# A change to a kernel

A Trainium2 kernel in raw Bass. Each change is traced through the code before it is run; then its result is given, and at the end why.

## The inputs

From the reference program:

~~~python
kernel_name = 'mk_gnn_resnorm_d1_gnn_r8_fce729'
_drawn_inputs = setup_inputs
def setup_inputs(seed: int=0):
    np.random.seed(seed)
    _w = jnp.asarray
    def _rec_inputs():
        import jax
        import jax.numpy as jnp
        _gk = jax.random.key(seed)
        x = -8.776e-05 + 1 * jax.random.normal(jax.random.fold_in(_gk, 1), (6250, 512), jnp.float32)
        _s = jax.random.randint(jax.random.fold_in(_gk, 2), (50000,), 0, 6250, jnp.int32)
        _d = jax.random.randint(jax.random.fold_in(_gk, 3), (50000,), 0, 6250, jnp.int32)
        _loop = jnp.arange(6250, dtype=jnp.int32)
        src = jnp.concatenate([_s, _d, _loop])
        dst = jnp.concatenate([_d, _s, _loop])
        _o = jnp.argsort(dst, stable=True)
        src = src[_o]
        dst = dst[_o]
        return (x, src, dst)
    x, src, dst = _rec_inputs()
    def _L0_gnn_setup():
        import jax, jax.numpy as jnp
        import numpy as np
        N_NODES = 1250
        N_EDGES = 20000
        D_IN = 512
        D_HID = 512
        D_OUT = 512
        def _gcn_norm(edge_index, n_nodes):
            loop = jnp.arange(n_nodes, dtype=edge_index.dtype)
            src = jnp.concatenate([edge_index[0], loop])
            dst = jnp.concatenate([edge_index[1], loop])
            deg = jax.ops.segment_sum(jnp.ones_like(dst, dtype=jnp.float32), dst, num_segments=n_nodes)
            dinv = jnp.where(deg > 0, jax.lax.rsqrt(jnp.maximum(deg, 1.0)), 0.0)
            norm = dinv[src] * dinv[dst]
            return (src, dst, norm)
        def _gcn_conv(x, W, b, src, dst, norm, n_nodes):
            xw = x @ W
            msg = xw[src] * norm[:, None]
            out = jax.ops.segment_sum(msg, dst, num_segments=n_nodes)
            return out + b
        key = jax.random.key(seed)
        ks = jax.random.split(key, 8)
        x = jax.random.normal(ks[0], (N_NODES, D_IN), dtype=jnp.float32)
        edge_index = jax.random.randint(ks[1], (2, N_EDGES), 0, N_NODES, dtype=jnp.int64)
        def glorot(k, fan_in, fan_out):
            s = jnp.sqrt(6.0 / (fan_in + fan_out))
            return jax.random.uniform(k, (fan_in, fan_out), dtype=jnp.float32, minval=-s, maxval=s)
        W1 = glorot(ks[2], D_IN, D_HID)
        W2 = glorot(ks[3], D_HID, D_OUT)
        W3 = glorot(ks[4], D_OUT, D_OUT)
        b1 = jnp.zeros((D_HID,), jnp.float32)
        b2 = jnp.zeros((D_OUT,), jnp.float32)
        b3 = jnp.zeros((D_OUT,), jnp.float32)
        return {'x': x, 'edge_index': edge_index, 'W1': W1, 'b1': b1, 'W2': W2, 'b2': b2, 'W3': W3, 'b3': b3}
    _L0_gnn_all = _L0_gnn_setup()
    _L0_gnn_in = {k: v for k, v in _L0_gnn_all.items() if k in ('W1', 'b1', 'W2', 'b2', 'W3', 'b3')}
    del _L0_gnn_all
    return {'x': x, 'src': src, 'dst': dst, 'L0_gnn_W1': _L0_gnn_in['W1'], 'L0_gnn_b1': _L0_gnn_in['b1'], 'L0_gnn_W2': _L0_gnn_in['W2'], 'L0_gnn_b2': _L0_gnn_in['b2'], 'L0_gnn_W3': _L0_gnn_in['W3'], 'L0_gnn_b3': _L0_gnn_in['b3']}
def setup_inputs(seed=0):
    import zlib
    import numpy as np
    out = dict(_drawn_inputs(seed))
    spreads = {'L0_gnn_b1': (0.0, 0.1), 'L0_gnn_b2': (0.0, 0.1), 'L0_gnn_b3': (0.0, 0.1)}
    factors = {}
    for name, (base, spread) in spreads.items():
        noise = np.random.default_rng([zlib.crc32(name.encode()), seed]).standard_normal(out[name].shape)
        drawn = base * np.exp(spread * noise) if base else spread * noise
        out[name] = jnp.asarray(drawn.astype(out[name].dtype))
    for name, factor in factors.items():
        out[name] = (out[name] * factor).astype(out[name].dtype)
    return out
~~~

## The kernel

This version passes the check below. Parts that the changes do not touch are left out, as marked.

~~~python
from contextlib import ExitStack
import concourse.bass as bass
from concourse import mybir
F32 = mybir.dt.float32
I32 = mybir.dt.int32
F32R = mybir.dt.float32r
BF16 = mybir.dt.bfloat16
U8 = mybir.dt.uint8
ALU = mybir.AluOpType
ACT = mybir.ActivationFunctionType
AX = mybir.AxisListType
P = 128
EPS = 1e-5
LAYERS = 3
CPQ = 4
QUADS = 4
CPS = CPQ * QUADS
LPG = 8
CPW = 3
CPG = CPW * CPQ
# ... lines 21 to 27 stand in the diff
Y0_SLOTS = 4
A0_SLOTS = 4
WIDE0_SLOTS = 2
BOUNDARY = 3
FIRST_SOURCE = 20
BLOCK = 4
YSLOTS = 8
ASLOTS = 5
WIDE_SLOTS = 5
WINDOW = 5
WIN_EDGES = 128
# ... lines 39 to 51 left out
def gcn_three_layers_resnorm(nc, x, src, dst, W1, b1, W2, b2, W3, b3, out):
# ... lines 53 to 55 left out
    TILES = -(-N // P)
# ... lines 57 to 86 left out
    DENSE_GROUPS, EARLY_GROUPS = dense_groups(DENSE), dense_groups(EARLY_DENSE)
# ... lines 88 to 92 left out
    DENSE_CHUNKS = group_chunk(DENSE_GROUPS) + DENSE
# ... lines 94 to 97 left out
    GROUP = [(layer, own) for layer in range(LAYERS) for own in range(FIRST[layer], GROUPS)]
    QUAD = [(g, a) for g, (layer, own) in enumerate(GROUP) for a in range(CPW) if quad_chunks(own, a)]
    ALL_GROUPS = len(GROUP)
    ALL_QUADS = len(QUAD)
    GROUP_AT = [sum(layer < l for layer, own in GROUP) for l in range(LAYERS + 1)]
    QUAD_AT = [sum(GROUP[g][0] < l for g, a in QUAD) for l in range(LAYERS + 1)]
    QUADS_TO = [sum(h <= g for h, a in QUAD) for g in range(ALL_GROUPS)]
    LAYER_QUADS = [QUAD_AT[l + 1] - QUAD_AT[l] for l in range(LAYERS)]
    DENSE_QUADS = LAYER_QUADS[1]
    BLOCKS = (TILES - 1) // BLOCK + 1
    UNITS = BLOCKS * DENSE
    WPT = -(-P // (HALVES * WINDOW))
    WINDOWS = DENSE * WPT
# ... lines 111 to 116 stand in the diff
    WIDTH = TILES * WINDOW
    HALF = WIDTH // 2
    IOTA = HALF + P
    HOT = WIDTH + WIDTH % 2
    HALF_AT = 256
    TILES_UP = 1 << (TILES - 1).bit_length()
    WIN_AT = 11
    WIN_PACE = 4
# ... lines 125 to 132 left out
    UNITS_TO = [0, DENSE_QUADS - 6, DENSE_QUADS - LAST_WINDOW]
    LAST_TO = DENSE_QUADS - 3
# ... lines 135 to 138 left out
    def block_of(b):
        return [0] if b == 0 else list(range(BLOCK * (b - 1) + 1, BLOCK * b + 1))
    def source(k):
        return (FIRST_SOURCE + k) % TILES
    def unit_quads(layer):
        last = DENSE if layer == LAYERS - 1 else 0
        inner = UNITS - DENSE - last
        return ([-1] * DENSE + [UNITS_FROM + (UNITS_TO[layer] - UNITS_FROM) * k // inner for k in range(inner)]
                + [UNITS_TO[layer] + (LAST_TO - UNITS_TO[layer]) * k // DENSE for k in range(last)])
    UNIT_QUAD = [unit_quads(layer) for layer in range(LAYERS)]
    def load_quads(quads):
        at = [-1] * (BLOCK + 1)
        for b in range(2, BLOCKS):
            free = max(0, quads[(b - 1) * DENSE - 1] + 1)
            at += [free + (quads[b * DENSE] - 3 - free) * k // BLOCK for k in range(BLOCK)]
        return at
    LOAD_QUAD = [load_quads(quads) for quads in UNIT_QUAD]
    SPLIT_QUAD = [[-1, 0, 0, 1, 1] + [q + 2 for q in quads[BLOCK + 1:]] for quads in LOAD_QUAD]
# ... lines 157 to 169 left out
    def units_at(layer, q):
        return [u for u in range(UNITS) if UNIT_QUAD[layer][u] == q]
    def splits_at(layer, q):
        return [k for k in range(TILES) if SPLIT_QUAD[layer][k] == q]
    def first_quad(layer, own):
        return QUAD.index((GROUP.index((layer, own)), 0)) - QUAD_AT[layer]
    def finish_quads(layer):
        if layer > 0:
            sparse = [(first_quad(layer, LAST_GROUP[t] + 1), 0, t) for t in range(DENSE, LOOP_TILES)]
            return sorted(sparse + [(UNIT_QUAD[layer][UNITS - DENSE + t] + 1, 1, t) for t in range(DENSE)])
# ... lines 180 to 194 left out
    def window_bank(w):
        return DENSE_BANKS[w % 2] if w < EARLY_WINDOWS else BUILD_BANK
# ... lines 197 to 199 left out
    def resident(layer, k):
        return k == 0 or source(k) >= DENSE and SPLIT_QUAD[layer][k] < touch_quad(layer, source(k))
# ... lines 202 to 206 left out
    def residual_quads():
        due = {t: at for at, late, t in FINISH[LAYERS - 1]}
        left, found = set(range(TILES)), []
        for j in range(TILES):
            q = RES_FROM + j * (UNITS_TO[LAYERS - 1] - RES_FROM) // TILES
            t = min((t for t in left if residual_split(t) < q), key=lambda t: (t == TILES - 1, due.get(t, DENSE_QUADS), t))
# ... lines 213 to 216 left out
    assert RESIDUAL[-1][1] == TILES - 1 and all(q < at for q, t in RESIDUAL for at, late, u in FINISH[LAYERS - 1] if u == t)
# ... lines 218 to 237 left out
    PAIR_REACH = CPW * P + WIDE
    FAR = SHARE + PAIR_REACH - LINE
    LAST_ROWS = len(quad_chunks(GROUPS - 1, 0)) * WIDE
    assert CPS * N == EDGES and TILES * P - N < P
    assert SPARE * N <= EDGES * P and E == EDGES + N and EDGES % N == 0
    assert D == 512 and LIST_STEPS % 2 == 0 and LAST < P and TAIL_EDGES and CHUNKS <= COLS
    assert (TILES - 1) % X_BATCH == 0 and FULL_BLOCKS + 1 == ROW_BLOCKS == LINE_BLOCKS
# ... lines 245 to 252 stand in the diff
    assert all(q < LAYER_QUADS[layer] for layer in range(LAYERS) for q, late, t in FINISH[layer])
    assert all(abs(a[0] - b[0]) > 1 for a, b in zip(FINISH[0], FINISH[0][1:])) and len(pair_of(0)) == PAIR and Y0_SLOTS == 2 * PAIR
    assert all(len(windows_at(q)) <= WIDE0_SLOTS for q in UNIT0_QUAD) and REST_AT + 2 < UNITS0_FROM and (TILES - 1) % PAIR == 0
    assert all(SPLIT0_QUAD[b] < UNIT0_QUAD[b * EARLY_DENSE] for b in range(PAIRS0))
    assert 0 < EARLY_GROUPS and group_chunk(EARLY_GROUPS + BOUNDARY) >= EARLY_DENSE * (EDGES // N + 1) + BOUNDARY * CPW
    assert FAR > 0 and (P - 2) * SHARE + SHARE + PAIR_REACH <= E and LAST_SHARE < LINE
    lines_dram = nc.dram_tensor("lines_dram", [P * LINE, 1], I32, kind="Internal").ap()
    a_dram = nc.dram_tensor("a_dram", [DENSE * P, TILES * P], U8, kind="Internal").ap()
    y_dram = [nc.dram_tensor(f"y{l}_dram", [TILES * P, D], F32, kind="Internal").ap() for l in range(LAYERS)]
    with ExitStack() as ctx:
# ... lines 263 to 277 left out
        ident = sb("ident", [P, P], F32)
        ones = sb("ones", [P, P], F32)
# ... lines 280 to 294 left out
        deg = sb("deg", [P, 3, TILES], F32)
        ln = sb("ln", [P, 24], F32)
        with ExitStack() as shared:
            def first(name, shape, dt):
                return shared.enter_context(nc.sbuf_tensor(name, shape, dt))
            row_sb = first("row_sb", [P, D], F32)
            y0_words = first("y0_words", [P, 4, D], F32)
            onehot = first("onehot", [P, STORE_QUADS, CPQ, P], F32)
            ring = first("ring", [P, RING, D], F32)
            w2_sb = first("w2_sb", [P, FB, D], F32)
            w123 = first("w123", [P, FB, D], F32)
            bias = first("bias", [P, LAYERS, D], F32)
# ... lines 307 to 319 left out
        assert RING - RING_QUADS * CPQ == 2 * (YSLOTS - 4) and WIDE_SLOTS == FB + 1
# ... lines 321 to 333 left out
        def places(chunks, width):
            return carve(2 * chunks * width // 2).bitcast(BF16).rearrange("p (b c n) -> p b c n", b=2, c=chunks)
# ... lines 336 to 351 left out
        assert cut[0] <= CPS * D
        counts = tmp[0:LOW, COLS:COLS + LIST_GROUPS * MIDS]
        assert LIST_GROUPS * MIDS <= 2 * COLS
# ... lines 355 to 357 left out
        assert 2 * P + 2 * TILES + 3 <= D and LIST_GROUPS <= P
# ... lines 359 to 370 left out
        assert cut[0] <= CPS * D
# ... lines 372 to 376 left out
        assert b_at + 4 * D <= STORE_QUADS * CPQ * P
        near_src = small[:, 0:LINE].bitcast(I32)
        far_dst = small[:, LINE:LINE + FAR].bitcast(I32)
        assert LINE + FAR <= b_at
# ... lines 381 to 385 left out
        assert CHUNKS + GROUPS <= COLS
# ... lines 387 to 393 left out
        assert slots_at <= b_at
        def cutter(rows, words):
            used_words = [0]
            def cut_words(n):
                used_words[0] += n
                assert used_words[0] <= words
                return rows[:, used_words[0] - n:used_words[0]]
            return cut_words
        a_words = BLOCK * P // 4
# ... lines 403 to 416 left out
        assert CHUNKS + PAIR * P // 4 <= COLS
        inv_sum, eps_sum = deg[:, 1, :], deg[:, 2, :]
        assert len(y_rows) == len(y_parts) == YSLOTS and ASLOTS * a_words + y_words <= spare_words
        cut_extra, cut_spare = cutter(extra, extra_words), cutter(spare, spare_words)
        tile_words = TILES * P // 4
        a_words_all = cut_extra(2 * tile_words)
        a_tiles = [a_words_all[:, k * tile_words:(k + 1) * tile_words].bitcast(U8) for k in range(2)]
        v_hot = cut_extra(HOTS * HALVES * HALF_AT // 2).bitcast(BF16).rearrange("p (b h n) -> p b h n", b=HOTS, h=HALVES)
        lo_hot = cut_spare(HOTS * HALVES * P // 2).bitcast(BF16).rearrange("p (b h n) -> p b h n", b=HOTS, h=HALVES)
        v_cols = cut_spare(WIN_PARTS)
        lo_cols = cut_spare(WIN_PARTS)
        v_iota = cut_spare(IOTA // 2).bitcast(BF16)
        cut_tile = cutter(a_words_all, 2 * tile_words)
        win_dst = w2_sb[:, 2:4, :].rearrange("p k n -> p (k n)")[:, 0:WIN_BLOCKS * (WIN_EDGES + 1)].bitcast(I32).rearrange("p (b e) -> p b e", b=WIN_BLOCKS)
        win_src = cut_tile(WIN_BLOCKS * WIN_EDGES).bitcast(I32).rearrange("p (b e) -> p b e", b=WIN_BLOCKS)
        dst_win = win_dst.bitcast(F32)
# ... lines 433 to 441 stand in the diff
        a0_slots += [cut_spare(PAIR * P // 4).bitcast(U8)]
        assert len(a0_slots) == A0_SLOTS and len(y0_low) == Y0_SLOTS and WIDE0_SLOTS * PAIR * P == D
        spare_rows = w1_sb.rearrange("p k n -> p (k n)")
        moving, sign = (spare_rows[:, k * LINE:(k + 1) * LINE].bitcast(I32) for k in range(2))
        owner = spare_rows[:, 0:LINE_BLOCKS * P * PAIRS]
        line_from = kept[:, :, :].rearrange("p k n -> p (k n)").bitcast(F32)
        packed = kept[:, :, :].rearrange("p k n -> p (k n)")[:, 0:LINE]
        ends = bias[:, 0:2, :].rearrange("p l n -> p (l n)")[:, 0:LINE].bitcast(I32)
        assert LINE <= b_at and 2 * LINE <= FB * D and LINE <= 2 * D and LINE_BLOCKS * P * PAIRS <= 2 * COLS
        dst_keep = wT[:, 2:4, :].rearrange("p k n -> p (k n)")[:, 0:LIST_CHUNKS]
        dst_off = w23[:, 3, 0:CPS]
        ps = ctx.enter_context(nc.psum_tensor("ps", [P, 8, 512], F32))
        ORDER_BANK, TURN_BANK, PRODUCT_BANK, DEG_BANK = 4, 4, 5, 7
        LAST_TURN_BANK, LAST_PRODUCT_BANK = 6, 2
        LIST_BANK, OWNER_BANK, HIGH_BANK = 2, 7, 0
        X_BANK, BIAS_BANK, IOTA_BANK = 4, 5, 7
        GROUP_BANK, PLACE_BANK = 4, 2
        SLOT_AT, FIRST_AT = 3 * P, 3 * P
# ... lines 460 to 465 stand in the diff
        iota_spread = sem("iota_spread")
        bias_spread = sem("bias_spread")
        x_spread = sem("x_spread")
        pads_ready = sem("pads_ready")
        line_consts = sem("line_consts")
        near_loaded = sem("near_loaded")
        owner_ready = sem("owner_ready")
        line_found = sem("line_found")
# ... lines 474 to 542 left out
        win_summed = sem("win_summed")
# ... lines 544 to 546 left out
        win_turned = sem("win_turned")
        win_columns = sem("win_columns")
# ... lines 549 to 554 left out
        y_loaded = [sem(f"y_loaded{k}") for k in range(YSLOTS)]
# ... lines 556 to 593 left out
        def closes_layer(n):
            return n + 1 in QUAD_AT
        def chunks_of(n):
            g, a = QUAD[n]
            return quad_chunks(own_of(g), a)
        def loads_of(k, layer, tile):
            return sum((TILES * (m - 1) + j) % YSLOTS == k for m in range(1, layer + 1) for j in LOADED[m] if m < layer or j <= tile)
        def loads0_of(slot, k):
            return sum(j % Y0_SLOTS == slot for j in LOADED0 if j <= k)
        def units_before(layer, b):
            return (layer - 1) * UNITS + b * DENSE
        def slot_users(layer, tile):
            return units_before(layer, BLOCK_OF[tile - YSLOTS] + 1) if tile >= YSLOTS else units_before(layer, 0)
# ... lines 607 to 621 left out
        def _(sp):
# ... lines 623 to 631 left out
            def load_rows(near, edges, width, first):
                for a, rows in NEAR_PARTS:
                    sp.dma_start(near[a:a + rows, 0:width],
                                 bass.AP(edges.tensor, a * SHARE + first, [[SHARE, rows], [1, width]])).then_inc(near_loaded, 16)
            def load_near(near, edges, width):
                load_rows(near, edges, width, 0)
# ... lines 638 to 689 left out
            def load_a0(u):
# ... lines 691 to 696 left out
                width = P * len(pair_of(b))
                sp.dma_start(a0_slots[u % A0_SLOTS][:, 0:width],
                             a_dram[P * t:P * (t + 1), P * source0(PAIR * b):P * source0(PAIR * b) + width]).then_inc(a0_loaded[u % A0_SLOTS], 16)
# ... lines 700 to 711 left out
            def store_a(q):
                for t in range(DENSE):
# ... lines 714 to 716 left out
            def load_a(layer, u):
                b, t = divmod(u, DENSE)
                n = units_before(layer, 0) + u
                first, width = P * source(block_of(b)[0]), P * len(block_of(b))
                if n >= ASLOTS:
                    sp.wait_ge(a_ready, n - ASLOTS + 1)
                sp.dma_start(a_slots[n % ASLOTS][:, 0:width],
                             a_dram[P * t:P * (t + 1), first:first + width]).then_inc(a_loaded[n % ASLOTS], 16)
            def load_y(layer, tile):
# ... lines 726 to 728 left out
                sp.dma_start(y_rows[n % YSLOTS][:, 1, :], node_rows(y_dram[layer], source(tile), 0, P)).then_inc(y_loaded[n % YSLOTS], 16)
# ... lines 730 to 752 left out
            def start_dense(layer):
                if layer == 1:
                    for k in range(2):
                        sp.wait_ge(a_stored[k], 16 * ((DENSE + 1 - k) // 2))
# ... lines 757 to 824 left out
        def _(pool):
# ... lines 826 to 830 left out
            pool.memset(ident[:, :], 0.0).then_inc(consts_ready, 1)
            pool.memset(ones[:, :], 1.0).then_inc(consts_ready, 1)
            pool.wait_ge(consts_ready, 2)
            pool.affine_select(out=ident[:, :], in_=ident[:, :], compare_op=ALU.not_equal, fill=1.0, base=0,
# ... lines 835 to 837 left out
            for row, by, width, base, down in rows:
                pool.iota(row, [[by, width]], base=base, channel_multiplier=down,
# ... lines 840 to 842 left out
            for row, by, width, base, down in rows:
                pool.iota(row, [[by, width]], base=base, channel_multiplier=down,
# ... lines 845 to 858 left out
            def window_consts():
                pool.iota(count_iota, [[1, IOTA]], base=-HALF, channel_multiplier=0,
                          allow_small_or_imprecise_dtypes=True).then_inc(win_consts, 1)
                pool.iota(before_win.rearrange("p (t k) -> p t k", k=PARTS_PER_TILE), [[0, BEFORE_TILES], [WINDOW, PARTS_PER_TILE]], base=0,
                          channel_multiplier=0, allow_small_or_imprecise_dtypes=True).then_inc(win_consts, 1)
            def gather_windows():
                pool.wait_ge(win_found, 1)
                for b in range(WIN_BLOCKS):
                    for rows, edges, width in ((win_dst, dst, WIN_EDGES + 1), (win_src, src, WIN_EDGES)):
                        pool.indirect_dma_start(rows[:, b, 0:width], None, bass.AP(edges.tensor, 0, [[1, E], [1, 1]]),
                                                bass.IndirectOffsetOnAxis(ap=win_idx[:, b:b + 1], axis=0)).then_inc(win_loaded, 16)
            def gather_quad(n):
                layer = layer_of(QUAD[n][0])
                if n in QUAD_AT:
# ... lines 873 to 916 left out
        def _(pe):
            def turn_list(rows, at):
                for b in range(ROW_BLOCKS):
                    mm = pe.transpose(turned[:, at + b * P:at + (b + 1) * P], rows[:, b * P:(b + 1) * P], ident[:, :])
# ... lines 921 to 926 left out
            pe.matmul(ps[:, GROUP_BANK, 0:LIST_GROUPS], ones[0:1, :], firsts, start=True, stop=True)
            pe.matmul(ps[0:LIST_GROUPS, GROUP_BANK, LIST_GROUPS:LIST_GROUPS + 1], firsts, ones[0:1, 0:1],
# ... lines 929 to 942 left out
            def merge_counts():
                pe.wait_ge(counts_copied, 1)
                for m in range(MIDS):
                    mm = pe.transpose(ps[0:LIST_GROUPS, GROUP_BANK, 256 + m * LOW:256 + (m + 1) * LOW],
                                      counts[:, m:LIST_GROUPS * MIDS:MIDS], ident[0:LOW, 0:LOW])
# ... lines 948 to 954 left out
            def count_any(j, buf, first, last):
                pe.wait_ge(any_places, j + 1)
                for k in range(CPS):
                    mm = pe.matmul(ps[:, DEG_BANK, 0:TILES], any_lo_hot[:, buf, k, :], any_hi_hot[:, buf, k, :],
                                   start=(first and k == 0), stop=(last and k == CPS - 1), skip_group_check=True)
# ... lines 960 to 967 left out
            def turn_weight(w, j):
                bank = weight_bank(0)
                for i in range(FB):
                    mm = pe.transpose(bank[:, i * P:(i + 1) * P], w[:, i, j * P:(j + 1) * P], ident[:, :])
# ... lines 972 to 977 left out
            def spread_bias(l):
                bank = weight_bank(0)
                for k in range(FB):
                    mm = pe.matmul(bank[:, k * P:(k + 1) * P], b_row[0:1, l, k * P:(k + 1) * P], ones[0:1, :],
# ... lines 982 to 1008 left out
            pe.matmul(ps[0:1, ORDER_BANK, 0:1], broken[:, 9:10], ones[:, 0:1], start=True, stop=True).then_inc(order_summed, 1)
            def turn_lines():
                pe.wait_ge(lines_ready, 1)
                for b in range(LINE_BLOCKS):
                    pe.transpose(turned[:, LIST_BANK * 512 + b * P:LIST_BANK * 512 + (b + 1) * P], lines_f[:, b * P:(b + 1) * P], ident[:, :])
                for b in range(LINE_BLOCKS):
                    mm = pe.matmul(turned[0:1, HIGH_BANK * 512 + b * P:HIGH_BANK * 512 + (b + 1) * P], hi_f[:, b:b + 1], ident[:, :],
# ... lines 1016 to 1018 left out
                pe.matmul(ps[:, GROUP_BANK, 0:WINDOWS_USED], ones[0:1, :], lo_f[0:1, OFFSET:CHUNKS:CPW],
                          start=True, stop=True).then_inc(low_spread, 1)
                for k in range(CPQ):
                    mm = pe.matmul(ps[k * WIDE:(k + 1) * WIDE, IOTA_BANK, SLOT_AT:SLOT_AT + GROUPS], ones[0:1, 0:WIDE],
# ... lines 1023 to 1026 left out
                pe.matmul(ps[:, GROUP_BANK, FIRST_AT:FIRST_AT + BOUNDARY], ones[0:1, :], first_tiles[0:1, :],
                          start=True, stop=True).then_inc(first_spread, 1)
            def sum_quad(n):
                r, (g, a) = n % RING_QUADS, QUAD[n]
                layer = layer_of(g)
                opens, closes = a == 0, n + 1 == QUADS_TO[g]
                pe.wait_ge(hot_ready, n + 1)
                if opens and g >= BANKS:
                    pe.wait_ge(slots_split, g - BANKS + 1)
                if not closes_layer(n):
                    pe.wait_ge(gathered[r], landed(n))
                for k in range(len(chunks_of(n))):
                    if closes_layer(n):
                        pe.wait_ge(last_gathered[k], 16 * (layer + 1))
                    mm = pe.matmul(ps[k * WIDE:(k + 1) * WIDE, g % BANKS, :], wide_hot[:, r, k, :], ring[:, r * CPQ + k, :],
                                   start=opens, stop=closes, tile_position=(0, k * WIDE), skip_group_check=True)
                mm.then_inc(summed, 1)
            def place_group(g):
                own = own_of(g)
                rows = LAST_ROWS if own == GROUPS - 1 else P
                pe.wait_ge(place_ready, g + 1)
                pe.wait_ge(slots_split, g + 1)
                if g > 0:
                    pe.wait_ge(added, 2 * g)
                pe.matmul(ps[:, PLACE_BANK, :], place_hot[0:rows, g % 2, :], slots_high[0:rows, :], start=True, stop=False)
                pe.matmul(ps[:, PLACE_BANK, :], place_hot[0:rows, g % 2, :], slots_low[0:rows, :],
                          start=False, stop=True).then_inc(placed, 1)
            def turn_done_tile(t):
# ... lines 1055 to 1063 left out
                for k in range(FB):
                    mm = pe.transpose(ps[:, TURN_BANK, k * P:(k + 1) * P], acc[:, D * t + k * P:D * t + (k + 1) * P], ident[:, :])
                mm.then_inc(tile_turned, 1)
            def turn_tile(t):
# ... lines 1068 to 1070 left out
                for k in range(FB):
                    mm = pe.transpose(ps[:, TURN_BANK, k * P:(k + 1) * P], row_sb[:, k * P:(k + 1) * P], ident[:, :])
# ... lines 1073 to 1076 left out
                    pe.wait_ge(h_ready, t)
                for k in range(FB):
                    mm = pe.matmul(ps[:, bank, :], turned_sb[:, k * P:(k + 1) * P], w123[:, k, :],
                                   start=(k == 0), stop=(k == FB - 1))
                mm.then_inc(tile_multiplied, 1)
            def sum_starts():
                pe.wait_ge(win_masks, 1)
                pe.wait_ge(w_copied, W_STEPS)
# ... lines 1085 to 1097 stand in the diff
                if w > EARLY_WINDOWS:
                    pe.wait_ge(win_kept, w)
                elif w > 1:
                    pe.wait_ge(win_kept, w - 1)
                for h in range(HALVES):
                    mm = pe.matmul(ps[:, window_bank(w), HALF_AT * h:HALF_AT * h + WIDTH], lo_hot[:, w % HOTS, h, :],
                                   v_hot[:, w % HOTS, h, 0:WIDTH], start=True, stop=True)
                mm.then_inc(win_built, 1)
# ... lines 1106 to 1112 left out
            def dense0_unit(u):
                b, t = divmod(u, EARLY_DENSE)
                bank = DENSE_BANKS[u % 2]
# ... lines 1116 to 1128 left out
            def dense_unit(layer, u):
                b, t = divmod(u, DENSE)
                n = units_before(layer, 0) + u
                bank = UNIT_BANKS[n % len(UNIT_BANKS)]
                if t == 0:
                    pe.wait_ge(split_ready, TILES * (layer - 1) + block_of(b)[-1] + 1)
                pe.wait_ge(a_ready, n + 1)
                if n >= len(UNIT_BANKS):
                    pe.wait_ge(dense_added, n - len(UNIT_BANKS) + 1)
                tiles = block_of(b)
                for k, tile in enumerate(tiles):
                    for part in range(2):
                        mm = pe.matmul(ps[:, bank, :], wide_slots[n % WIDE_SLOTS][:, P * k:P * (k + 1)],
                                       y_parts[(TILES * (layer - 1) + tile) % YSLOTS][:, part, :],
                                       start=(k == 0 and part == 0), stop=(k == len(tiles) - 1 and part == 1))
                mm.then_inc(dense_done, 1)
# ... lines 1145 to 1157 stand in the diff
                    windows, units = windows_at(q), units0_at(q)
                    sum_quad(q)
                    for w in windows[:1]:
                        build_window(w)
                    if a == 0 and q > 0:
                        place_group(g - 1)
                    if not units:
                        for w in windows[1:2]:
# ... lines 1166 to 1177 left out
            def last_tile(layer):
                place_group(GROUP_AT[layer + 1] - 1)
# ... lines 1180 to 1183 left out
                for k in range(FB):
                    mm = pe.transpose(ps[:, LAST_TURN_BANK, k * P:(k + 1) * P], tile_of(TILES - 1)[:, k * P:(k + 1) * P], ident[:, :])
# ... lines 1186 to 1233 left out
        def _(act):
# ... lines 1235 to 1252 left out
            def root():
                act.wait_ge(deg_ready, 1)
                act.activation(deg[:, 1, :], deg[:, 0, :], ACT.Sqrt).then_inc(sqrt_done, 1)
# ... lines 1256 to 1302 left out
            def keep_windows(windows):
                for w in windows:
# ... lines 1305 to 1308 left out
                    counted = ps[:, window_bank(w), :].rearrange("p (h c) -> p h c", h=HALVES)[:, :, 0:WIDTH].rearrange("p h (s n) -> p h s n", n=WINDOW)
                    a_rows = a_tiles[t % 2].rearrange("p (s n) -> p s n", n=P)
                    node = HALVES * WINDOW * k
                    if k < WPT - 1:
                        act.copy(a_rows[:, :, node:node + HALVES * WINDOW].rearrange("p s (h n) -> p h s n", h=HALVES), counted
                                 ).then_inc(win_kept, 1)
                    else:
                        act.copy(a_rows[:, :, node:node + WINDOW], counted[:, 0, :, :])
                        act.copy(a_rows[:, :, node + WINDOW:P], counted[:, 1, :, 0:LAST_NODES]).then_inc(win_kept, 1)
            def high_part(layer, tile):
                n = TILES * (layer - 1) + tile
                if tile in LOADED[layer]:
                    act.wait_ge(y_loaded[n % YSLOTS], 16 * loads_of(n % YSLOTS, layer, tile))
                if slot_users(layer, tile) > 0:
                    act.wait_ge(dense_done, slot_users(layer, tile))
                act.copy(y_parts[n % YSLOTS][:, 0, :],
                         y_rows[n % YSLOTS][:, 1, :] if tile in LOADED[layer] else tile_of(source(tile))).then_inc(high_ready, 1)
# ... lines 1326 to 1331 left out
            def widen_a0(u):
                width = P * len(pair_of(u // EARLY_DENSE))
# ... lines 1334 to 1336 left out
                act.copy(wide0[:, u % WIDE0_SLOTS, 0:width], a0_slots[u % A0_SLOTS][:, 0:width]).then_inc(a0_ready, 1)
            def widen_a(layer, u):
                n = units_before(layer, 0) + u
                width = P * len(block_of(u // DENSE))
# ... lines 1341 to 1343 left out
                act.copy(wide_slots[n % WIDE_SLOTS][:, 0:width], a_slots[n % ASLOTS][:, 0:width]).then_inc(a_ready, 1)
            def dense_layer(layer):
                if layer == 1:
                    for k in range(2):
                        act.wait_ge(a_stored[k], 16 * ((DENSE + 1 - k) // 2))
                    act.wait_ge(tile_multiplied, TILES)
                high_part(layer, 0)
                for u in units_at(layer, -1):
                    widen_a(layer, u)
                for q in range(DENSE_QUADS):
                    g = QUAD[QUAD_AT[layer] + q][0]
                    for tile in splits_at(layer, q):
                        high_part(layer, tile)
                    for u in units_at(layer, q + 1):
# ... lines 1358 to 1361 left out
                    if QUAD_AT[layer] + q + 1 == QUADS_TO[g]:
# ... lines 1363 to 1370 left out
                if layer == LAYERS - 1:
                    for t in finished_at(layer, DENSE_QUADS - 1)[-1:]:
                        root_turn(TURN_OF[layer][t])
            def first_layer():
                for q in range(LAYER_QUADS[0]):
                    g = QUAD[q][0]
# ... lines 1377 to 1429 left out
        def _(dve):
# ... lines 1431 to 1449 left out
            dve.scalar_tensor_tensor(out=owner, in0=line_from, scalar=share[:, 2:3], in1=owner,
                                     op0=ALU.is_lt, op1=ALU.mult).then_inc(owner_ready, 1)
# ... lines 1452 to 1500 left out
            def check_ends():
                link(dve.tensor_tensor(near_src, near_src, ends, ALU.mult))
# ... lines 1503 to 1515 left out
            def check_rest():
                lead = near_at[:, :]
                mark(dve.scalar_tensor_tensor(out=lead, in0=near_dst[:, 0:SHARE:NEAR], scalar=-float(E // N), in1=lead,
                                              op0=ALU.mult, op1=ALU.add))
# ... lines 1520 to 1525 left out
                mark(dve.tensor_scalar(broken[:, 2:3], broken[:, 2:3], -float(P - 1), None, ALU.add))
                mark(dve.tensor_scalar(broken[:, 6:7], broken[:, 10:11], -float(WIDE - 1), None, ALU.add))
                mark(dve.tensor_scalar(broken[:, 8:9], broken[:, 8:9], -1.0, float(WINDOW), ALU.mult, ALU.add))
                mark(dve.tensor_scalar(broken[:, 7:8], used[:, DENSE_CHUNKS - 1:DENSE_CHUNKS], -float(P * DENSE - 1), None, ALU.add))
                mark(dve.tensor_scalar(broken[:, 12:13], used[:, EARLY_CHUNKS - 1:EARLY_CHUNKS], -float(P * EARLY_DENSE - 1), None, ALU.add))
                mark(dve.tensor_scalar(broken[:, 3:4], broken[:, 3:4], -float(MOST_ENDS), None, ALU.add))
                mark(dve.tensor_scalar(broken[:, 4:5], broken[:, 4:5], -float(MOST_NEAR), None, ALU.add))
                mark(dve.tensor_tensor(broken[:, 5:6], broken[:, 5:6], share[:, 0:1], ALU.mult))
                caught_up()
                mark(dve.tensor_tensor(broken[:, 7:8], broken[:, 7:8], broken[:, 12:13], ALU.max))
                link(dve.tensor_scalar(broken[:, 13:14], broken[:, 13:14], -1.0, float(2 * NEAR - 1 - AHEAD - SPARE), ALU.mult, ALU.add))
# ... lines 1537 to 1566 left out
            link(dve.tensor_scalar(tile_col[:, 2:3], tile_col[:, 1:2], 1.0, None, ALU.add))
# ... lines 1568 to 1596 left out
            def keep_groups():
# ... lines 1598 to 1604 left out
                mark(dve.tensor_scalar(slot_i, ps[:, IOTA_BANK, SLOT_AT:SLOT_AT + GROUPS], own_slot[:, 0:1], None, ALU.add))
                mark(dve.tensor_scalar(mask[:, 0, :], lows, own_place[:, 0:1], 0.5, ALU.is_le, ALU.mult))
# ... lines 1607 to 1612 left out
                dve.tensor_scalar(mask[:, 1, :], lows, own_place[:, 0:1], 0.5, ALU.is_gt, ALU.mult).then_inc(groups_ready, 1)
# ... lines 1614 to 1616 left out
                for part in range(2):
                    dve.scalar_tensor_tensor(out=mask0[:, part, :], in0=ps[:, GROUP_BANK, FIRST_AT:FIRST_AT + BOUNDARY],
                                             scalar=float(EARLY_DENSE - part), in1=mask[:, part, EARLY_GROUPS:EARLY_GROUPS + BOUNDARY],
                                             op0=ALU.is_ge, op1=ALU.mult).then_inc(mask0_ready, 1)
                dve.wait_ge(mask0_ready, 2)
            def invert_degrees(twice):
                d, root, t1 = deg[:, 0, :], deg[:, 1, :], deg[:, 2, :]
                dve.tensor_scalar(d, ps[:, DEG_BANK, 0:TILES], 1.0, None, ALU.add).then_inc(deg_ready, 1)
                dve.wait_ge(sqrt_done, 1)
                link(dve.reciprocal(root, root))
                link(dve.tensor_tensor(t1, root, root, ALU.mult))
                link(dve.tensor_tensor(t1, t1, d, ALU.mult))
                link(dve.tensor_scalar(t1, t1, -0.5, 1.5, ALU.mult, ALU.add))
                link(dve.tensor_tensor(dinv[:, :], root, t1, ALU.mult))
                dve.tensor_scalar(dinv_sum[:, :], dinv[:, :], twice, None, ALU.mult).then_inc(dinv_ready, 1)
                dve.wait_ge(dinv_ready, 1)
            def place_any(j, buf, first):
                if not first:
                    dve.wait_ge(any_counted, j - 1)
                for hot, iota, values, width in ((any_lo_hot, place_iota, lo_f, P), (any_hi_hot, tile_iota, any_tile, TILES)):
                    one = dve.tensor_tensor(hot[:, buf, :, :], iota[:, :].unsqueeze(1).broadcast_to([P, CPS, width]),
                                            values[:, bass.ds(CPS * j, CPS)].unsqueeze(2).broadcast_to([P, CPS, width]),
# ... lines 1639 to 1658 left out
            def add_group(g, units=0, residuals=0):
# ... lines 1660 to 1670 left out
                for part in range(2):
                    rows = tile_of(t + part)
                    near = mask0[:, part, g:g + 1] if g < BOUNDARY else mask[:, part, own:own + 1]
                    dve.scalar_tensor_tensor(out=rows, in0=ps[:, PLACE_BANK, :], scalar=near,
                                             in1=rows, op0=ALU.mult, op1=ALU.add).then_inc(added, 1)
            def bias_rows(layer, t, h=h_sb, bank=PRODUCT_BANK, turn=None):
# ... lines 1677 to 1681 left out
                dve.scalar_tensor_tensor(out=h[:, :], in0=ps[:, bank, :] if layer == 0 else tile_of(t),
                                         scalar=dinv_sum[:, bass.ds(t, 1)], in1=bias[:, 0, :] if layer == 0 else ps[:, BIAS_BANK, :],
                                         op0=ALU.mult, op1=ALU.add).then_inc(h_ready, 1)
            def norm_rows(t):
# ... lines 1686 to 1689 left out
                dve.scalar_tensor_tensor(out=row, in0=tile_of(t), scalar=dinv_sum[:, bass.ds(t, 1)], in1=ps[:, BIAS_BANK, :],
                                         op0=ALU.mult, op1=ALU.add).then_inc(ln_step, 1)
                dve.wait_ge(x_spread, t + 1)
                dve.wait_ge(ln_step, done + 1)
                dve.tensor_tensor(row, row, ps[:, X_BANK, :], ALU.add).then_inc(ln_step, 1)
# ... lines 1695 to 1701 left out
                dve.tensor_scalar(ln[:, 8:9], ln[:, 7:8], EPS, None, ALU.add).then_inc(ln_step, 1)
# ... lines 1703 to 1707 left out
                dve.tensor_scalar(row_sb[:, :], row, ln[:, 6:7], ln[:, 10:11], ALU.subtract, ALU.mult).then_inc(o_ready, 1)
            def scale_sums():
                mark(dve.reciprocal(inv_sum, dinv_sum[:, :]))
                caught_up()
                link(dve.scalar_tensor_tensor(out=eps_sum, in0=inv_sum, scalar=EPS, in1=inv_sum, op0=ALU.mult, op1=ALU.mult))
            def add_residual(j, groups, units):
# ... lines 1714 to 1718 left out
                dve.tensor_tensor(buf, buf, ps[:, BIAS_BANK, :], ALU.add).then_inc(x_biased, 1)
# ... lines 1720 to 1723 left out
                dve.scalar_tensor_tensor(out=tile_of(t), in0=buf, scalar=inv_sum[:, t:t + 1], in1=tile_of(t),
                                         op0=ALU.mult, op1=ALU.add).then_inc(x_added, 1)
# ... lines 1726 to 1728 left out
            def begin_norm(k, t):
# ... lines 1730 to 1736 left out
                dve.tensor_scalar(ln[:, at + 8:at + 9], ln[:, at + 7:at + 8], eps_sum[:, t:t + 1], None, ALU.add).then_inc(norm_step, 1)
            def finish_norm(k, t):
# ... lines 1739 to 1742 left out
                dve.tensor_scalar(tile_of(t), tile_of(t), ln[:, at + 6:at + 7], ln[:, at + 10:at + 11],
                                  ALU.subtract, ALU.mult).then_inc(o_ready, 1)
# ... lines 1745 to 1755 left out
            def window_masks():
                dve.wait_ge(win_consts, 2)
                dve.tensor_copy(v_iota, count_iota)
                dve.tensor_scalar(before_win, before_win, own_place[:, 0:1], None, ALU.is_gt).then_inc(win_masks, 1)
                for b in range(WIN_BLOCKS):
                    mark(dve.tensor_scalar(win_idx[:, b:b + 1], own_place[:, :], float(TILE_FACTOR), float(TILE_FACTOR * P * b), ALU.mult, ALU.add))
                    mark(dve.tensor_scalar(own_node[:, b:b + 1], own_place[:, :], float(WINDOW), float(WINDOW * P * b), ALU.mult, ALU.add))
                caught_up()
                link(dve.tensor_scalar(win_idx, win_idx, TILE_SHIFT, None, ALU.arith_shift_right))
                link(dve.tensor_copy(own_tile, win_idx))
                link(dve.scalar_tensor_tensor(out=own_node, in0=own_tile, scalar=float(P - WINDOW * PARTS_PER_TILE), in1=own_node,
                                              op0=ALU.mult, op1=ALU.add))
            def find_windows():
                dve.wait_ge(win_summed, 1)
                for b in range(WIN_BLOCKS):
# ... lines 1771 to 1777 stand in the diff
                mark(dve.tensor_scalar(win_limit, win_first, -1.0, float(DENSE_EDGES - HALF), ALU.mult, ALU.add))
                dve.tensor_copy(win_idx, win_first).then_inc(win_found, 1)
                caught_up()
            def value_windows():
                wide = [P, WIN_BLOCKS, WIN_EDGES]
                dve.wait_ge(win_loaded, 16 * 2 * WIN_BLOCKS)
                mark(dve.tensor_scalar(v_win.bitcast(I32), win_src, 7, TILES_UP - 1, ALU.arith_shift_right, ALU.bitwise_and))
# ... lines 1785 to 1788 left out
                mark(dve.tensor_tensor(keep_win, dst_win[:, :, 0:WIN_EDGES], dst_win[:, :, 1:WIN_EDGES + 1], ALU.is_equal))
                held = win_src.bitcast(F32)
                link(dve.tensor_tensor(held, count_iota[:, 0:WIN_EDGES].unsqueeze(1).broadcast_to(wide), dst_win[:, :, 0:WIN_EDGES], ALU.subtract))
                for b in range(WIN_BLOCKS):
                    mark(dve.scalar_tensor_tensor(out=keep_win[:, b, :], in0=held[:, b, :], scalar=win_limit[:, b:b + 1],
                                                  in1=keep_win[:, b, :], op0=ALU.is_lt, op1=ALU.mult))
                caught_up()
                for b in range(WIN_BLOCKS):
                    mark(dve.tensor_scalar(held[:, b, :], dst_win[:, b, 0:WIN_EDGES], own_node[:, b:b + 1], 1.0, ALU.subtract, ALU.add))
                caught_up()
                mark(dve.scalar_tensor_tensor(out=keep_win, in0=held, scalar=float(WINDOW + 1), in1=keep_win, op0=ALU.is_lt, op1=ALU.mult))
                link(dve.scalar_tensor_tensor(out=v_win, in0=v_win, scalar=float(WINDOW), in1=held, op0=ALU.mult, op1=ALU.add))
                caught_up()
                dve.tensor_tensor(v_win, v_win, keep_win, ALU.mult).then_inc(win_values, 1)
# ... lines 1803 to 1809 stand in the diff
                    dve.wait_ge(win_built, w - HOTS + 1)
                for h in range(HALVES):
                    at = HALVES * w + h
                    dve.tensor_scalar(lo_hot[:, w % HOTS, h, :], v_iota[:, HALF:HALF + P], lo_cols[:, at:at + 1], None, ALU.is_equal)
                    one = dve.tensor_scalar(v_hot[:, w % HOTS, h, 0:HOT], v_iota[:, 0:HOT], v_cols[:, at:at + 1], None, ALU.is_equal)
                one.then_inc(win_hot, 1)
            def build(q):
                if q == 2:
# ... lines 1818 to 1826 left out
            def low_part(layer, tile):
                n = TILES * (layer - 1) + tile
                dve.wait_ge(high_ready, n + 1)
                dve.tensor_tensor(y_parts[n % YSLOTS][:, 1, :], y_rows[n % YSLOTS][:, 1, :] if tile in LOADED[layer] else tile_of(source(tile)),
                                  y_parts[n % YSLOTS][:, 0, :].bitcast(F32), ALU.subtract).then_inc(split_ready, 1)
# ... lines 1832 to 1836 left out
            def add0_unit(u, groups):
# ... lines 1838 to 1843 left out
                dve.scalar_tensor_tensor(out=rows, in0=ps[:, DENSE_BANKS[u % 2], :], scalar=0.5, in1=rows,
                                         op0=ALU.mult, op1=ALU.add).then_inc(dense0_added, 1)
            def add_unit(layer, u, groups, residuals=0):
# ... lines 1847 to 1853 left out
                rows = tile_of(u % DENSE)
                dve.scalar_tensor_tensor(out=rows, in0=ps[:, UNIT_BANKS[n % len(UNIT_BANKS)], :], scalar=0.5, in1=rows,
                                         op0=ALU.mult, op1=ALU.add).then_inc(dense_added, 1)
            def dense_layer(layer):
# ... lines 1858 to 1861 left out
                for u in units_at(layer, -1):
                    add_unit(layer, u, GROUP_AT[layer])
                    units += 1
                for q in range(DENSE_QUADS):
                    n = QUAD_AT[layer] + q
                    g, a = QUAD[n]
                    residuals = residuals_by(q) if layer == LAYERS - 1 else 0
                    if q > 0:
                        for u in units_at(layer, q - 1):
# ... lines 1871 to 1879 left out
                    for t in done:
                        if t < DENSE:
# ... lines 1882 to 1897 left out
                if layer == LAYERS - 1:
                    for t in finished_at(layer, DENSE_QUADS - 1)[-1:]:
                        finish_norm(TURN_OF[layer][t], t)
            def first_layer():
                for q in range(LAYER_QUADS[0]):
                    g, a = QUAD[q]
# ... lines 1904 to 1929 left out
            def add_any(layer, i, t):
# ... lines 1931 to 1940 left out
                dve.tensor_tensor(tile_of(t), tile_of(t), ps[:, 0, :], ALU.add).then_inc(any_added, 1)
# ... lines 1942 to 2006 left out
~~~

## The check

Each version is built for the chip and then run in the instruction-level simulator with its race detector on. The run must end, and the outputs must be finite and agree with the reference within bounds. A version can fail by a data race, a semaphore race, a deadlock, NaN or inf, wrong values, a read of memory that it has not written, or a refusal by the build. The simulator fills memory that was never written with NaN and refuses most reads of bytes that still belong to an earlier tile. The race detector takes semaphore waits and drains, with what follows from them, as order. Queue order serves between TensorE's matmuls and transposes, except in the row-tile case below; on another engine it does not order a compute instruction's write after an earlier compute instruction's read, whatever the distance. It also counts as data races, when nothing orders them, two engines on one PSUM bank and 32-partition quadrant, reads included; two matmuls from different row tiles of one tiling mode into one bank and quadrant; and two Pool instructions in which different Q7 cores both read or both write the same 16 partitions, the cores being counted from each operand's start partition. A wait on an engine's compute instruction covers its earlier compute instructions. Most reads of SBUF or PSUM bytes last written under another tensor's name are refused, padding included.

## Change 1, to the kernel above

~~~diff
--- before.py
+++ after.py
@@ -21,7 +21,7 @@
 OFFSET = 10
 RING_QUADS = 5
 STORE_QUADS = 7
-DENSE = 19
+DENSE = 20
 DENSE_SPARE = 700
 EARLY_DENSE = 8
 PAIR = 2
@@ -111,6 +111,8 @@
     PARTS_PER_TILE = HALVES * WPT
     WIN_PARTS = HALVES * WINDOWS
     WIN_BLOCKS = -(-WIN_PARTS // P)
+    FULL_WIN_BLOCKS = WIN_BLOCKS - 1
+    REST_PARTS = WIN_PARTS - FULL_WIN_BLOCKS * P
     LAST_NODES = P - WINDOW * (PARTS_PER_TILE - 1)
     TILE_SHIFT = 15
     TILE_FACTOR = (1 << TILE_SHIFT) // PARTS_PER_TILE + 1
@@ -245,8 +247,8 @@
     assert LIST_GROUPS % COUNTS == 0 and COUNTS % 2 == 0 and GPB * MIDS <= 256
     assert N <= 1 << SRC_BITS and P == 1 << 7 and SRC_BITS + 13 + BITS == 32 and 0 < LAST_SHARE < SHARE
     assert LINE * P > EDGES
-    assert (TILES - 1) % BLOCK == 0 and DENSE > 3 * BLOCK - 2 and YSLOTS == 2 * BLOCK and WIN_PARTS <= 512 and WIDTH <= HALF_AT
-    assert HOT <= IOTA <= HALF_AT and 0 < LAST_NODES < WINDOW and 32 * WIN_BLOCKS <= P and DENSE <= 32
+    assert (TILES - 1) % BLOCK == 0 and DENSE > 3 * BLOCK - 2 and YSLOTS == 2 * BLOCK and WIN_PARTS - 512 <= 8 and WIDTH <= HALF_AT
+    assert HOT <= IOTA <= HALF_AT and 0 < LAST_NODES < WINDOW and 32 * WIN_BLOCKS <= HALF_AT and DENSE <= 32
     assert all(r * TILE_FACTOR >> TILE_SHIFT == r // PARTS_PER_TILE for r in range(WIN_PARTS)) and P * WIN_BLOCKS * TILE_FACTOR < 1 << 24
     assert all(sorted(t for q, late, t in finish) == list(range(LOOP_TILES)) for finish in FINISH)
     assert all(LAST_GROUP[t] + 1 < GROUPS for t in range(LOOP_TILES)) and window_quad(WINDOWS - 1) < LAYER_QUADS[0] - 1
@@ -433,9 +435,10 @@
         v_win, lo_win, keep_win = (cut_tile(WIN_BLOCKS * WIN_EDGES).rearrange("p (b e) -> p b e", b=WIN_BLOCKS) for _ in range(3))
         count_iota = row_sb[:, 0:IOTA]
         BEFORE_TILES = -(-P * WIN_BLOCKS // PARTS_PER_TILE)
-        before_win = cut_tile(BEFORE_TILES * PARTS_PER_TILE)
+        before_win = a_words_all[:, 2 * WIN_BLOCKS * WIN_EDGES:2 * WIN_BLOCKS * WIN_EDGES + BEFORE_TILES * PARTS_PER_TILE]
+        assert BEFORE_TILES * PARTS_PER_TILE <= 2 * WIN_BLOCKS * WIN_EDGES
         a0_words = cut_extra(2 * PAIR * P // 4)
-        win_sums = cut_spare(2 * DENSE)
+        win_sums = cut_tile(2 * DENSE)
         own_tile, own_node, win_first, win_limit = (cut_spare(WIN_BLOCKS) for _ in range(4))
         win_idx = cut_spare(WIN_BLOCKS).bitcast(I32)
         a0_slots += [a0_words[:, k * PAIR * P // 4:(k + 1) * PAIR * P // 4].bitcast(U8) for k in range(2)]
@@ -460,6 +463,7 @@
         BUILD_BANK, DENSE_BANKS = 5, (3, 6)
         UNIT_BANKS = (3, 6, 4)
         TURN_BANKS = (BUILD_BANK, 6)
+        REST_BANK = DENSE_BANKS[0]
         iota_ps = ps[:, IOTA_BANK, 2 * P:3 * P]
         turned = ps[:, :, :].rearrange("p b n -> p (b n)")
         consts_ready = sem("consts_ready")
@@ -1085,13 +1089,14 @@
                 for b in range(WIN_BLOCKS):
                     pe.matmul(ps[:, BUILD_BANK, 32 * b:32 * b + DENSE], before_win[:, P * b:P * (b + 1)], deg[:, 0, 0:DENSE],
                               start=True, stop=True)
-                pe.matmul(ps[:, BUILD_BANK, P:P + DENSE], ones[:, :], deg[:, 0, 0:DENSE], start=True, stop=True).then_inc(win_summed, 1)
+                pe.matmul(ps[:, BUILD_BANK, HALF_AT:HALF_AT + DENSE], ones[:, :], deg[:, 0, 0:DENSE], start=True, stop=True).then_inc(win_summed, 1)
             def turn_windows(k):
                 rows = (v_win, lo_win)[k]
                 pe.wait_ge(win_values, 1)
-                for b in range(WIN_BLOCKS):
-                    width = min(P, WIN_PARTS - P * b)
-                    mm = pe.transpose(ps[:, TURN_BANKS[k], P * b:P * b + width], rows[0:width, b, :], ident[0:width, 0:width])
+                for b in range(FULL_WIN_BLOCKS):
+                    pe.transpose(ps[:, TURN_BANKS[k], P * b:P * (b + 1)], rows[:, b, :], ident[:, :])
+                mm = pe.transpose(ps[:, REST_BANK, REST_PARTS * k:REST_PARTS * (k + 1)], rows[0:REST_PARTS, FULL_WIN_BLOCKS, :],
+                                  ident[0:REST_PARTS, 0:REST_PARTS])
                 mm.then_inc(win_turned, 1)
             def build_window(w):
                 pe.wait_ge(win_hot, w + 1)
@@ -1145,13 +1150,16 @@
             def dense_layer(layer):
                 for u in units_at(layer, -1):
                     dense_unit(layer, u)
-                for q in range(DENSE_QUADS):
-                    g, a = QUAD[QUAD_AT[layer] + q]
-                    sum_quad(QUAD_AT[layer] + q)
-                    if a == 0 and q > 0:
-                        place_group(g - 1)
-                    for u in units_at(layer, q):
-                        dense_unit(layer, u)
+                for first in range(0, DENSE_QUADS, 2):
+                    pair = range(first, min(first + 2, DENSE_QUADS))
+                    for q in pair:
+                        sum_quad(QUAD_AT[layer] + q)
+                    for q in pair:
+                        g, a = QUAD[QUAD_AT[layer] + q]
+                        if a == 0 and q > 0:
+                            place_group(g - 1)
+                        for u in units_at(layer, q):
+                            dense_unit(layer, u)
             def first_layer():
                 for q in range(LAYER_QUADS[0]):
                     g, a = QUAD[q]
@@ -1771,7 +1779,7 @@
                     mark(dve.scalar_tensor_tensor(out=win_sums[:, 0:DENSE], in0=tile_iota[:, 0:DENSE], scalar=own_tile[:, b:b + 1],
                                                   in1=ps[:, BUILD_BANK, 32 * b:32 * b + DENSE], op0=ALU.is_equal, op1=ALU.mult))
                     mark(dve.scalar_tensor_tensor(out=win_sums[:, DENSE:2 * DENSE], in0=tile_iota[:, 0:DENSE], scalar=own_tile[:, b:b + 1],
-                                                  in1=ps[:, BUILD_BANK, P:P + DENSE], op0=ALU.is_lt, op1=ALU.mult))
+                                                  in1=ps[:, BUILD_BANK, HALF_AT:HALF_AT + DENSE], op0=ALU.is_lt, op1=ALU.mult))
                     caught_up()
                     link(dve.tensor_reduce(win_first[:, b:b + 1], win_sums, AX.X, ALU.add))
                 link(dve.tensor_tensor(win_first, win_first, own_node, ALU.subtract))
@@ -1803,7 +1811,10 @@
             def keep_columns(k):
                 dve.wait_ge(win_turned, k + 1)
                 columns = (v_cols, lo_cols)[k]
-                dve.tensor_scalar(columns, ps[:, TURN_BANKS[k], 0:WIN_PARTS], (-float(HALF + 1), 0.0)[k], None, ALU.add).then_inc(win_columns, 1)
+                plus = (-float(HALF + 1), 0.0)[k]
+                dve.tensor_scalar(columns[:, 0:512], ps[:, TURN_BANKS[k], :], plus, None, ALU.add)
+                dve.tensor_scalar(columns[:, 512:WIN_PARTS], ps[:, REST_BANK, REST_PARTS * k:REST_PARTS * (k + 1)], plus, None,
+                                  ALU.add).then_inc(win_columns, 1)
                 dve.wait_ge(win_columns, k + 1)
             def stage_window(w):
                 if w >= HOTS:
~~~

### Trace

1. The diff, hunk by hunk.
 - `DENSE = 20`: resizes windows, units, tile split and assertions.
 - `FULL_WIN_BLOCKS`, `REST_PARTS`: new shape constants.
 - Assertions: the limits on `WIN_PARTS` and `32 * WIN_BLOCKS` change.
 - Buffers: `before_win` becomes an overlay in `a_words_all`; `win_sums` moves from `spare` to the tile area.
 - `REST_BANK = DENSE_BANKS[0]`, which is bank 3.
 - `sum_starts`: total moves from column 128 to column 256 of bank 5. `turn_windows`: four full blocks stay in bank 5 or 6, the rest goes to bank 3.
 - PE `dense_layer`: two `sum_quad` calls now precede placements and units.
 - `find_windows`: reads the moved total.
 - `keep_columns`: one read becomes two, the second from bank 3.

2. The sizes. TILES = 49, and WPT = ceil(128 / 10) = 13 with two halves. WINDOWS goes from 247 to 260, WIN_PARTS from 494 to 520, WIN_BLOCKS from 4 to 5. FULL_WIN_BLOCKS = 4 and REST_PARTS = 8. `WIN_PARTS - 512 <= 8` holds with equality, and `32 * 5 = 160 <= 256` holds. LAST_NODES is 128 - 5·25 = 3, as before. `DENSE > 3 * BLOCK - 2` is 20 > 10. `FIRST_SOURCE` stays 20, so `source(0)` is 20 and not below DENSE. The schedule assertions depend on group tables left out.

3. Do the tile-area overlays collide? `tile_words` is 49·128/4 = 1568, so 3136 words. `win_src` takes 0–639, `v_win` 640–1279, `lo_win` 1280–1919, `keep_win` 1920–2559. `win_sums` takes 2560–2599, within 3136. BEFORE_TILES = ceil(640/26) = 25, so `before_win` is 650 words at 1280–1929, over `lo_win` and ten words of `keep_win`; the new assertion is 650 <= 1280. Its last reader is the `sum_starts` matmul group. `find_windows` begins with `dve.wait_ge(win_summed, 1)`, and that increment sits on the last matmul, which covers the earlier ones. The later DVE writes in `value_windows` follow that wait, provided it is called after `find_windows`, as its `win_loaded` wait implies: the Pool gather waits for `win_found`. All views belong to one tensor. The overlay closes.

4. `win_sums` is written and read by DVE with `mark`, `caught_up` and `link`. ACT's first window copies into `a_tiles` come behind `win_built`, which follows PE's wait on `win_hot`, which follows those DVE instructions. `win_dst` needs 5·129 = 645 of 1024 words in `w2_sb[:, 2:4]`. `spare` grows by 52 for the two column buffers and 5 for the small ones, and loses 38: 19 words net. Its total cannot be formed because `spare_words` is not printed.

5. Bank 5 in `sum_starts`. Block b writes 32b to 32b+19: 0–19, 64–83 for b = 2, 128–147 for b = 4. The total at 256–275 is now clear of block 4, where column 128 would have overlapped. `before_win[:, 512:640]` lies inside 650 columns. DVE reads both places after `win_summed`. Each matmul is a group of its own, so the first-flag clearing of bits loses no partial sum.

6. `turn_windows` operands. For b = 0..3 the transposes fill columns 0–511 of bank 5 (k = 0) or 6 (k = 1). The rest transposes `rows[0:8, 4, :]`, an [8, 128] operand with an 8×8 identity, into `ps[:, 3, 0:8]` for k = 0 and `ps[:, 3, 8:16]` for k = 1. Shapes agree, and `columns[:, 512:520]` takes eight words.

7. Is bank 3 safe between the two turns? In the old code k = 0 touched only bank 5 and k = 1 only bank 6, so DVE could read one while PE wrote the other. Now PE's k = 0 group ends with `mm.then_inc(win_turned, 1)`. DVE's `keep_columns(0)` waits for `win_turned` >= 1 and reads bank 3, columns 0:8, on all four quadrants. PE's `turn_windows(1)` has one wait, `pe.wait_ge(win_values, 1)`, already met at k = 0. It then writes bank 3, columns 8:16, on all four quadrants. The Trainium skill's PSUM page states that two engines on one bank and quadrant collide even at disjoint columns, and asks for guarding by bank.

8. Which line could order that pair? `win_columns` is raised by `keep_columns`, but the printed wait on it, `dve.wait_ge(win_columns, k + 1)`, is DVE's own. DVE's wait for `win_turned` >= 1 orders the read after the first transpose, not before the second. The only other route would be a PE wait between the two calls, such as `hot_ready` in a `sum_quad` between them. The call sites of `turn_windows`, and DVE's order of hot building against `keep_columns`, are left out. On the printed lines nothing orders the k = 1 write against the k = 0 read.

9. Other users of bank 3. `window_bank(0)` is bank 3; `build_window(0)` waits `win_hot` >= 1, which DVE raises after the columns it consumes. That use is ordered. For k = 1 alone, the DVE read follows `win_turned` >= 2. Not all earlier users of bank 3 are visible.

10. PE `dense_layer`, first pair: `sum_quad(0)`, `sum_quad(1)`, then units of quads 0 and 1. Can PE stall forever? For three-quad groups, when quad q closes g and q+1 opens g+1, `sum_quad(q+1)` waits `slots_split` for group g-1, whose quads were summed in earlier pairs, and `place_group(g-2)` was issued then too. That chain closes for such groups.

11. Another wait is `hot_ready`. DVE's iteration q opens with `if q > 0: for u in units_at(layer, q - 1)`, where a unit's sum must wait for PE's unit. PE now issues units of quad q-1 after `sum_quad(q)` when q is odd. If the hot for q is made by DVE after that point, both wait forever; if it is made ahead or on another engine, they do not. The maker of `hot_ready` is left out, so this remains a possible deadlock, in layer 1.

12. `keep_columns` on DVE: two instructions write disjoint parts of `columns`, the increment is on the second, and the wait covers the first. `ps[:, TURN_BANKS[k], :]` has 512 columns, equal to 0:512. A PSUM source with a float immediate is legal for VectorE.

13. Weighing. The arithmetic of 520 columns is carried through consistently, so wrong values are unlikely. The first fault met would be in layer 0: the shared rest bank, written by PE for k = 1 with no printed wait on DVE's k = 0 read. The pairing in layers 1 and 2 carries a later, less certain deadlock risk. The forecast is a PSUM bank conflict on bank 3, tempered by the unseen call sites.

Verdict before the run: it fails with a data race (chance of passing: 36 in 100).

### Result

The version failed with a data race.

~~~text
PsumBankConflict: PSUM bank conflict (core 0): PE WRITE(ps) and the earlier DVE READ(ps) both use PSUM bank 3, partitions 0-31, and nothing orders them: the earlier instruction is DVE instruction #454 and engine PE is only synchronized with DVE instructions through #452.
Prior Instruction I-24666 : DVE TensorScalarPtr out=[dt.float32@onehot_set+2816:[[3584, 128], [1, 8]]] in=[dt.float32@ps_set+1536:[[4096, 128], [1, 8]], -123] op0=AluOpType.add reverse0=False op1=AluOpType.bypass reverse1=False apply_transpose=False is_tensor_scalar_addr=False is_scalar_tensor_tensor=False is_tensor_tensor_scan=False negate_second_output=False  update:S[win_columns]++1
Current Instruction I-8401 :  PE Matmult out=[dt.float32@ps_set+1544:[[4096, 128], [1, 8]]] in=[dt.float32@ident_set:[[128, 8], [1, 8]], dt.float32@ring_set+12032:[[14336, 8], [1, 128]]] start_tensor_calc=True stop_tensor_calc=True is_transpose=True tile_size=(32, 128) tile_position=(0, 0)  update:S[win_turned]++1
~~~

## Trying a fix

Steps 7 and 8 found this fault. DVE #454 is the `keep_columns(0)` read at `ps_set+1536`, bank 3 columns 0:8. The PE write at `ps_set+1544` is the second rest transpose, columns 8:16. PE is ordered only through #452, so it needs a wait on `win_columns`.

~~~diff
--- before.py
+++ after.py
@@ -1096,4 +1096,6 @@
                 for b in range(FULL_WIN_BLOCKS):
                     pe.transpose(ps[:, TURN_BANKS[k], P * b:P * (b + 1)], rows[:, b, :], ident[:, :])
+                if k > 0:
+                    pe.wait_ge(win_columns, k)
                 mm = pe.transpose(ps[:, REST_BANK, REST_PARTS * k:REST_PARTS * (k + 1)], rows[0:REST_PARTS, FULL_WIN_BLOCKS, :],
                                   ident[0:REST_PARTS, 0:REST_PARTS])
~~~

The second rest transpose now follows the DVE instruction that raises `win_columns` to 1, which is the bank 3 read itself. That read needs only `win_turned` at 1, so no cycle appears, and the increment to 2 comes after PE's wait through `win_turned` at 2. No storage or count changes. The main remaining risk is the paired order in PE's `dense_layer`, which this race could have hidden and which depends on left-out `hot_ready` lines. Chance of passing: 66 in 100.

The patched version passed the check.

The run confirms that the wait orders the pair and that no second fault shows in the simulator; the patched version was not run on a chip. The patch cures the fault and keeps all of change 1. The added wait holds the second rest transpose, and PE's instructions after it, until DVE's first column reads are done. A wait at the head of `turn_windows` would also serve, but would hold the four bank 6 transposes too.

## Why change 1 failed

The deciding rule is the check's: two engines on one PSUM bank and quadrant with no order between them conflict, even at disjoint columns. In the kernel before change 1, k = 0 used only bank 5 and k = 1 only bank 6. On a chip (not run) the Trainium skill's PSUM page reports an error status and mostly wrong read data when such accesses overlap in time; nothing prevents that overlap here.

The trace in hindsight. Steps 7 and 8 decided it, and they hold. Step 8 left open a PE wait between the two calls at unprinted call sites; the message settles that none covers the read. Step 11 raised a possible deadlock from pairing `sum_quad` calls, resting on the unprinted maker of `hot_ready`; the patched version keeps that pairing and ends, so it does not deadlock in the simulator. Step 4's unformed `spare` total fits, since the version built.

To carry over. When a change gathers leftovers of several double-banked steps into one PSUM bank, check that the next TensorE write is ordered after the other engine's previous read of that bank and quadrant, even where the columns differ.
